# A change to a kernel

A Trainium2 kernel in Tile. Each change is traced through the code before it is run; then its result is given, and at the end why.

## The inputs

From the reference program:

~~~python
kernel_name = 'mk_cond_resid_d1_seqx_r2_c37050'
_drawn_inputs = setup_inputs
def setup_inputs(seed: int=0):
    np.random.seed(seed)
    _w = jnp.asarray
    def _rec_inputs():
        import jax
        import jax.numpy as jnp
        _rk = jax.random.key(seed)
        x = 7.22e-05 + 1 * jax.random.normal(jax.random.fold_in(_rk, 1), (8, 512, 1024), jnp.float32)
        _lenS = 512 - jax.random.randint(jax.random.fold_in(_rk, 7), (8,), 0, max(1, 512 // 4) + 1, jnp.int32)
        _lenS2 = 512 - jax.random.randint(jax.random.fold_in(_rk, 8), (8,), 0, max(1, 512 // 4) + 1, jnp.int32)
        cond_2048 = jax.random.bernoulli(jax.random.fold_in(_rk, 11), 0.5063, (8, 1024)).astype(jnp.float32)
        return (x, cond_2048)
    x, cond_2048 = _rec_inputs()
    def _L0_cond_setup():
        import jax, jax.numpy as jnp
        import numpy as np
        NH = 8
        NEG = -1e+30
        key = jax.random.key(seed)
        k1, k2, k3, k4 = jax.random.split(key, 4)
        B, D, T = (4, 512, 1024)
        x = jax.random.normal(k1, (B, D, T), dtype=jnp.float32)
        mask = jax.random.randint(k2, (B, T), 0, 2).astype(jnp.float32)
        lim = float(np.sqrt(6.0 / (D + D)))
        Wq = jax.random.uniform(k3, (D, D), dtype=jnp.float32, minval=-lim, maxval=lim)
        Wo = jax.random.uniform(k4, (D, D), dtype=jnp.float32, minval=-lim, maxval=lim)
        return {'x': x, 'mask': mask, 'Wq': Wq, 'Wo': Wo}
    _L0_cond_all = _L0_cond_setup()
    _L0_cond_in = {k: v for k, v in _L0_cond_all.items() if k in ('Wq', 'Wo')}
    del _L0_cond_all
    return {'x': x, 'cond_2048': cond_2048, 'L0_cond_Wq': _L0_cond_in['Wq'], 'L0_cond_Wo': _L0_cond_in['Wo']}
def setup_inputs(seed=0):
    import zlib
    import numpy as np
    out = dict(_drawn_inputs(seed))
    spreads = {}
    factors = {}
    for name, (base, spread) in spreads.items():
        noise = np.random.default_rng([zlib.crc32(name.encode()), seed]).standard_normal(out[name].shape)
        drawn = base * np.exp(spread * noise) if base else spread * noise
        out[name] = jnp.asarray(drawn.astype(out[name].dtype))
    for name, factor in factors.items():
        out[name] = (out[name] * factor).astype(out[name].dtype)
    return out
~~~

## The kernel

This version passes the check below. Parts that the changes do not touch are left out, as marked.

~~~python
import math
from collections import defaultdict, deque
from contextlib import ExitStack
import concourse.bass as bass
import concourse.tile as tile
from concourse import mybir
from concourse.masks import make_identity
from concourse._compat import with_exitstack
F32 = mybir.dt.float32
I32 = mybir.dt.int32
BF16 = mybir.dt.bfloat16
AF = mybir.ActivationFunctionType
ALU = mybir.AluOpType
AX = mybir.AxisListType
PSUM = bass.MemoryType.PSUM
# ... lines 16 to 19 left out
Q = 32
SHORT = 544
LONG = 576
TINY = 1e-26
@with_exitstack
def attention_of_all_tokens(ctx, tc, x, mask, out, ident, wqT, woT):
    nc = tc.nc
    B, D, T = x.shape
    P = 128
    DK = D // NH
    SCALE = 1.0 / math.sqrt(DK)
    ND = D // P
    NT = T // P
# ... lines 33 to 35 left out
    A = P // Q
    sb = ctx.enter_context(tc.tile_pool(name="gsb", bufs=2))
    ps = ctx.enter_context(tc.tile_pool(name="gps", bufs=2, space=PSUM))
    dr = ctx.enter_context(tc.tile_pool(name="gdr", bufs=2, space=DRAM))
    def bank(name):
        return ps.tile([P, NB], F32, tag="t", name=name, bufs=4)
    xs, cqs, ncs, npens = {}, {}, {}, {}
    def load_batch(b):
        xs[b] = []
        for c in range(ND):
            xt = sb.tile([P, T], F32, tag="x", name=f"x_{b}_{c}", bufs=ND)
# ... lines 47 to 64 left out
    def prep_tasks(b, pr):
        nm = f"{b}_{pr}"
        qT = sb.tile([P, T], F32, tag="qT", name=f"qT_{nm}", bufs=1)
        def project(n):
            cols = slice(n * NB, (n + 1) * NB)
            pq = bank(f"pq_{nm}_{n}")
            for dc in range(ND):
                nc.tensor.matmul(
                    pq,
                    wqT[:, dc, pr * P : (pr + 1) * P],
                    xs[b][dc][:, cols],
                    start=(dc == 0),
                    stop=(dc == ND - 1),
                )
            nc.scalar.copy(qT[:, cols], pq)
            if n < NN - 1:
                return
            for h in range(2):
                rows = slice(h * DK, (h + 1) * DK)
                q2 = sb.tile([P, T], F32, tag="q2", name=f"q2_{nm}_{h}", bufs=3)
                nc.sync.dma_start(q2[0:DK, :], qT[rows, :])
                nc.sync.dma_start(q2[DK:P, 0:NB], qT[rows, NB:T])
                nc.sync.dma_start(q2[DK:P, NB:T], qT[rows, 0:NB])
                k2 = sb.tile([P, NB], F32, tag="k2", name=f"k2_{nm}_{h}", bufs=3)
                nc.gpsimd.tensor_tensor(k2, q2[:, 0:NB], ncs[b], ALU.mult)
                q2s[b, pr, h], k2s[b, pr, h] = q2, k2
# ... lines 91 to 100 left out
        if (b, pr) not in vds:
# ... lines 102 to 109 left out
    es, rs, sums, ris, tes, rbs, cTs, avs = {}, {}, {}, {}, {}, {}, {}, {}
    def scores(u):
        b, pr, h, c = u
        nm = "%d_%d_%d_%d" % u
        q2, k2 = q2s[b, pr, h], k2s[b, pr, h]
        s = ps.tile([P, T], F32, tag="s", name=f"s_{nm}")
        for r in range(2):
            at = (c * P + r * NB) % T
            nc.tensor.matmul(
                s[:, r * NB : (r + 1) * NB],
                q2[r * DK : (r + 1) * DK, at : at + P],
                k2[r * DK : (r + 1) * DK, :],
                start=True,
                stop=True,
            )
        if c == 0:
            sums[b, pr, h] = sb.tile([P, NT], F32, tag="sum", name=f"sum_{nm}")
            rs[b, pr, h] = sb.tile([P, T // Q, NT, Q], F32, tag="r", name=f"r_{nm}")
        e = sb.tile([P, T], F32, tag="e", name=f"e_{nm}", bufs=3)
        least = sb.tile([P, 1], F32, tag="least", name=f"least_{nm}", bufs=4)
        nc.vector.tensor_tensor_reduce(
            e, s, npens[b], cqs[b][:, c : c + 1], BIG, ALU.add, ALU.min, least
        )
        nc.scalar.activation(
            e, e, AF.Exp, bias=least, scale=-1.0, accum_out=sums[b, pr, h][:, c : c + 1]
        )
        es[u] = e
    def turn(u):
        b, pr, h, c = u
        nc.vector.transpose(
            rs[b, pr, h][:, :, c, :], es.pop(u).rearrange("p (b j) -> p b j", j=Q)
        )
# ... lines 142 to 144 left out
    def shares(head):
        b, pr, h = head
        nm = "%d_%d_%d" % head
        ri = ris.pop(head)
        pt = bank(f"pr_{nm}")
# ... lines 150 to 152 left out
        row = dr.tile([NT, P], F32, tag="row", name=f"row_{nm}")
# ... lines 154 to 160 left out
    def attend(head, part):
        b, pr, h = head
        nm = "%d_%d_%d" % head
# ... lines 164 to 180 left out
        rows = slice(h * DK, (h + 1) * DK)
# ... lines 182 to 208 left out
    def output(b, ec, n):
        nm = f"{b}_{ec}_{n}"
# ... lines 211 to 213 left out
        po = bank(f"po_{nm}")
# ... lines 215 to 229 left out
    with tc.manual_schedule():
# ... lines 231 to 236 left out
        last = None
        for i in range(len(heads) + 1):
            head = heads[i] if i < len(heads) else None
            before = heads[i - 1] if i else None
            if head:
                b, pr, h = head
                if h == 0:
                    nxt = order.index((b, pr)) + 1
# ... lines 245 to 249 left out
            for s in range(NT // 2):
                for c in (2 * s, 2 * s + 1):
# ... lines 252 to 257 left out
                    last = (*head, c) if head else None
# ... lines 259 to 271 left out
def attention_of_kept_tokens(ctx, tc, x, mask, wq, wo, out, ident, wqT, woT, verdict, flag):
    nc = tc.nc
    B, D, T = x.shape
    P = 128
    DK = D // NH
    SCALE = 1.0 / math.sqrt(DK)
    ND = D // P
    NT = T // P
    NB = 512
    NN = T // NB
    A = P // Q
    NQ = 4
    G16 = D // Q
    TQ = T // A
    KQ = TQ // Q
# ... lines 287 to 289 left out
    NC = -(-LONG // P)
    LAST = NC - 1
    LP = LAST * P
    W = NC * P
    assert LP < SHORT <= LP + Q and LONG == LP + DK and DK == P // 2
    NK = KH = END = 0
    sizes, places = [], []
    heads = [slice(h * DK, (h + 1) * DK) for h in range(2)]
    def fit_to(n):
        nonlocal NK, KH, END
        NK, KH, END = n, n // 2, n - LP
        assert DK % END == 0
        sizes[:] = [P] * LAST + [END]
        places[:] = [slice(END + c * P, END + (c + 1) * P) for c in range(LAST)] + [slice(0, END)]
    sb = ctx.enter_context(tc.tile_pool(name="fsb", bufs=2))
    ps = ctx.enter_context(tc.tile_pool(name="fps", bufs=2, space=PSUM))
    dr = ctx.enter_context(tc.tile_pool(name="fdr", bufs=2, space=DRAM))
    keep = ctx.enter_context(tc.tile_pool(name="keep", bufs=1))
    within = keep.tile([P, Q], F32, name="within")
    key = keep.tile([P, NC], F32, name="key")
    kept = keep.tile([P, B], F32, name="kept")
    origin = keep.tile([P, NT], I32, name="origin")
    block_origin = keep.tile([P, B, KQ], I32, name="block_origin")
    pads = keep.tile([P, B, NC], F32, name="pads")
    pens = keep.tile([P, B, NC], F32, name="pens")
    blanks = keep.tile([P, B, NC], F32, name="blanks")
    low = keep.tile([P, 2, LAST], F32, name="low")
    lowest = keep.tile([P, Q], F32, name="lowest")
    sums = [keep.tile([P, 2, NC], F32, name=f"sums_{i}") for i in range(2)]
    ris = [keep.tile([P, Q], F32, name=f"ris_{i}") for i in range(2)]
    turned = keep.tile([B * A, KQ, B * A], F32, name="turned")
    tick = keep.tile([1, 1], F32, name="tick")
    seen = {}
    ranks = dr.tile([B * A, TQ], F32, name="ranks", bufs=1)
    rows_of_x = [dr.tile([T + 1, D], F32, name=f"xd_{b}", bufs=1) for b in range(B)]
    def bank(name, tag="t"):
        return ps.tile([P, NB], F32, tag=tag, name=name, bufs=2)
    weights = {}
    xs, xbars, xins, xcs, searches = {}, {}, {}, {}, {}
    stores = [[], []]
    homes_of_x = [keep.tile([P, G16, TQ], F32, name=f"x_{i}") for i in range(XB)]
    for b in range(B):
        xs[b] = homes_of_x[b % XB]
    def by_quarter(t, a):
        return t.rearrange("(g f) (a n) -> a f g n", f=Q, a=A)[a]
    def load_half(b, r):
        cols = slice(r * TQ // 2, (r + 1) * TQ // 2)
        for a in range(A):
# ... lines 338 to 347 stand in the diff
        )
# ... lines 349 to 358 stand in the diff
        if i == 0:
            xbars[b] = sb.tile([P, G16], F32, tag="xbar", name=f"xbar_{b}")
        cols = slice(i * ND, (i + 1) * ND)
        nc.vector.tensor_reduce(xbars[b][:, cols], xs[b][:, cols, :], axis=AX.X, op=ALU.add)
    def place_ranks(b):
        if b:
            rank = sb.tile([P, T], F32, tag="rank", name=f"rank_{b}", bufs=1)
        else:
            rank = ps.tile([P, 2, NB], F32, tag="s", name="rank_0").rearrange("p r n -> p (r n)")
        found = sb.tile([P, NC], F32, tag="found", name=f"found_{b}")
        if b:
            source = sb.tile([P, NC], I32, tag="source", name=f"source_{b}")
        else:
            source = keep.tile([P, NC], I32, name="source_0")
        searches[b] = rank, found, source
    def load_ranks(b, queue=None):
        place_ranks(b)
        (queue or nc.sync).dma_start(
# ... lines 377 to 379 left out
    def search(b, i, by_sign=False):
        rank, found, source = searches[b]
        junk = sb.tile([P, T], BF16, tag="junk", name=f"junk_{b}_{i}", bufs=1)
        col = slice(i, i + 1)
        n = T - i * P
        if by_sign:
# ... lines 386 to 393 left out
            nc.vector.tensor_scalar(
                source[:, col], found[:, col], 0.5, i * P + n / 2, ALU.mult, ALU.add
            )
            return
        nc.vector.tensor_scalar(
            junk[:, :n], rank[:, i * P :], key[:, col], 0.0, ALU.is_le, ALU.add, accum_out=found[:, col]
        )
        nc.vector.tensor_scalar(source[:, col], found[:, col], float(i * P), None, ALU.add)
# ... lines 402 to 408 stand in the diff
        if i == 0:
            xins[b] = []
        xin = sb.tile([P, D], F32, tag="xin", name=f"xin_{b}_{i}", bufs=NC)
        nc.gpsimd.indirect_dma_start(
            out=xin[:n, :],
            out_offset=None,
            in_=rows_of_x[b],
            in_offset=bass.IndirectOffsetOnAxis(ap=searches[b][2][:n, i : i + 1], axis=0),
        )
        xins[b].append(xin)
    def place_tokens(b):
        if b not in xcs:
            xcs[b] = sb.tile([P, ND, NK + 1], F32, tag="xc", name=f"xc_{b}", bufs=2)
    def collect(b, i, tag="t", copy=None):
# ... lines 423 to 425 left out
        pt = bank(f"xc_{b}_{i}", tag)
        for d in range(ND):
            nc.tensor.transpose(
                pt[:, d * n : (d + 1) * n], xin[:n, d * P : (d + 1) * P], ident[:n, :n]
            )
        (copy or nc.vector.tensor_copy)(
            xcs[b][:, :, i * P : i * P + n],
            pt[:, : ND * n].rearrange("p (d n) -> p d n", d=ND),
        )
    def put_mean(b):
        place_tokens(b)
        pm = bank(f"mean_{b}")
# ... lines 438 to 441 left out
        nc.vector.tensor_scalar(xcs[b][:, :, NK], pm[:, :ND], 1.0 / T, None, ALU.mult)
    qTs, qms, vs, tops, biases, shares = {}, {}, {}, {}, {}, {}
    def project(pair, hf):
        b, pr = pair
        nm = f"{b}_{pr}"
        if hf == 0:
            qTs[pair] = sb.tile([P, W], F32, tag="qT", name=f"qT_{nm}", bufs=2)
        qT = qTs[pair]
        n = KH + hf
        pq = bank(f"pq_{nm}_{hf}")
        for d in range(ND):
            nc.tensor.matmul(
                pq[:, :n],
                wqT[:, d, pr * P : (pr + 1) * P],
                xcs[b][:, d, hf * KH : hf * KH + n],
                start=(d == 0),
                stop=(d == ND - 1),
            )
        note(nc.scalar.copy(qT[:, hf * KH : (hf + 1) * KH], pq[:, :KH]))
        if hf == 1:
            nc.scalar.copy(
                qT[:, NK:W].rearrange("p (r k) -> p r k", k=END),
                pq[:, KH - END : KH].unsqueeze(1).to_broadcast([P, (W - NK) // END, END]),
            )
            qms[pair] = sb.tile([P, 1], F32, tag="qm", name=f"qm_{nm}", bufs=4)
            nc.vector.tensor_copy(qms[pair], pq[:, KH : KH + 1])
    def turn_values(pair, last):
        nm = "%d_%d" % pair
# ... lines 470 to 473 left out
        at, n = (LAST, 1) if last else (0, LAST)
        pt = bank(f"v_{nm}_{at}")
# ... lines 476 to 483 left out
    def square(pair):
        sq = sb.tile([P, NC, P], F32, tag="sq", name="sq_%d_%d" % pair, bufs=1)
        nc.scalar.activation(sq, vs[pair], AF.Square)
        return sq
    def top_of(pair, sq):
        nm = "%d_%d" % pair
        lengths = sb.tile([P, 2 * NC], F32, tag="len", name=f"len_{nm}")
        nc.vector.tensor_reduce(
# ... lines 492 to 494 left out
            op=ALU.add,
# ... lines 496 to 498 left out
    def bias_of(pair):
        b, pr = pair
        nm = f"{b}_{pr}"
        pt = bank(f"top_{nm}")
        nc.tensor.transpose(pt[:, :P], tops.pop(pair).to_broadcast([P, P]), ident)
        m = sb.tile([P, 1], F32, tag="m", name=f"m_{nm}")
        note(nc.vector.tensor_reduce(m, pt[:, :P], axis=AX.X, op=ALU.max))
        nc.vector.tensor_scalar(m, m, -SCALE, None, ALU.mult)
        biases[pair] = sb.tile([P, NC], F32, tag="bias", name=f"bias_{nm}")
        nc.vector.tensor_scalar(biases[pair], pens[:, b, :], m, None, ALU.add)
    def blank_share(pair):
        b, pr = pair
        nm = f"{b}_{pr}"
        share = sb.tile([P, NC], F32, tag="share", name=f"share_{nm}")
        nc.scalar.activation(share, biases[pair], AF.Exp)
        nc.vector.tensor_tensor(share, share, blanks[:, b, :], ALU.mult)
        nc.vector.tensor_tensor(share, pads[:, b, :], share, ALU.subtract)
        shares[pair] = share
    es, rbs, plain, cTs, avs, begun = {}, {}, {}, {}, {}, set()
    reader = [None, None]
# ... lines 519 to 529 stand in the diff
                    for r in range(2):
                        to = slice(r * DK, (r + 1) * DK)
                        at = c * P + r * DK
                        nc.tensor.matmul(
                            s[h][to, hf, :KH],
                            qT[heads[h], at : at + DK],
                            qT[heads[h], hf * KH : (hf + 1) * KH],
# ... lines 537 to 545 stand in the diff
                    to = slice(hf * DK, (hf + 1) * DK)
                    nc.tensor.matmul(
                        s[to, h, :KH],
                        qT[heads[h], LP : LP + DK],
                        qT[heads[h], hf * KH : (hf + 1) * KH],
# ... lines 551 to 557 stand in the diff
                of[h],
                AF.Exp,
                bias=biases[pair][:, c : c + 1],
                scale=SCALE,
                accum_out=acc[:, h, c : c + 1],
            )
        es[pair, c] = e
    def weigh(pair, c, cross):
        v, e = vs[pair], es[pair, c]
        first = (pair, c) not in begun
        begun.add((pair, c))
        if c == 0 and first:
            avs[pair] = [bank("av_%d_%d_%d" % (*pair, hf), "av") for hf in range(2)]
        for r in range(2):
            rows = slice(r * DK, (r + 1) * DK)
            hf = r ^ cross
            for h in range(2):
                mm = nc.tensor.matmul(
                    avs[pair][hf][heads[h], :KH],
                    v[rows, c, heads[h]],
                    e[rows, h, hf, :] if c < LAST else e[rows, h, :],
                    start=(c == 0 and first),
                    stop=(c == LAST),
                )
                if reader[1]:
                    tc.add_manual_dep(mm.ins, reader[1], behind, reason="other row tiles' banks")
# ... lines 584 to 594 stand in the diff
        weigh(pair, c - 1, cross)
    def place_contexts(pair):
        cTs[pair] = sb.tile([P, NK], F32, tag="cT", name="cT_%d_%d" % pair, bufs=2 * ND - 1)
        return cTs[pair]
    def end_values(pair):
        cT = place_contexts(pair)
        for hf, av in enumerate(avs.pop(pair)):
            nc.scalar.copy(cT[:, hf * KH : (hf + 1) * KH], av[:, :KH])
    def end_values_last(pair):
        cT = place_contexts(pair)
        for hf, av in enumerate(avs.pop(pair)):
            cols = slice(hf * KH, (hf + 1) * KH)
            nc.vector.tensor_tensor(cT[:, cols], av[:, :KH], plain[pair][:, cols], ALU.mult)
        nc.vector.tensor_copy(cT[:, NK - 1 : NK], qms.pop(pair))
    def spread(pair, inv):
        rb = sb.tile([P, W], F32, tag="rb", name="rb_%d_%d" % pair)
        rbs[pair] = rb.rearrange("p (c a j) -> p a c j", a=A, j=Q)
        plain[pair] = rb
        for at, n in ((0, LAST), (LAST, 1)):
            pt = bank("rb_%d_%d" % (pair[1], at))
            for i in range(n):
                for h in range(2):
                    nc.tensor.matmul(
                        pt[h * DK : (h + 1) * DK, i * P : (i + 1) * P],
                        inv[:, h, at + i : at + i + 1].to_broadcast([P, DK]),
                        ident,
# ... lines 621 to 623 left out
            nc.scalar.copy(rb[:, at * P : (at + n) * P], pt[:, : n * P])
    def inverses(pair):
        b, pr = pair
        acc, ri = sums[pr % 2], ris[pr % 2]
        nc.vector.tensor_tensor(
            acc, acc, shares.pop(pair).unsqueeze(1).to_broadcast([P, 2, NC]), ALU.add
# ... lines 630 to 637 left out
        b, pr = pair
# ... lines 639 to 642 left out
        row = dr.tile([P, Q], F32, tag="row", name=f"row_{b}_{pr}")
# ... lines 644 to 649 left out
    def sum_last(pair):
        rb = rbs[pair]
        end = rb[:, 0, LAST, :]
        nc.vector.tensor_tensor(end, end, rb[:, A // 2, LAST, :], ALU.add)
# ... lines 654 to 656 left out
    def contexts(pair):
        sum_last(pair)
        cT, rb = cTs[pair], rbs.pop(pair)
        full = cT[:, :LP].rearrange("p (c a j) -> p a c j", a=A, j=Q)
        nc.vector.tensor_tensor(full, full, rb[:, :, :LAST, :], ALU.mult)
        nc.vector.tensor_tensor(cT[:, LP:], cT[:, LP:], rb[:, 0, LAST, :END], ALU.mult)
        nc.vector.tensor_copy(cT[:, NK - 1 : NK], qms.pop(pair))
    ods, gs, wholes, pos = {}, {}, {}, {}
    def place_outputs(b):
        if b not in ods:
            ods[b] = dr.tile([NK, D], F32, tag="od", name=f"od_{b}")
        return ods[b]
    def output(b, i, k, of=2):
        n = sizes[i]
        parts = P // n
        w = D // parts
        if k == 0:
            pos[b, i] = bank(f"po_{b}_{i}")
        po = pos[b, i]
        for pr in range(k * ND // of, (k + 1) * ND // of):
            for j in range(parts):
                nc.tensor.matmul(
                    po[j * n : (j + 1) * n, :w],
                    cTs[b, pr][:, i * P : i * P + n],
                    woT[:, pr, j * w : (j + 1) * w],
                    start=(pr == 0),
                    stop=(pr == ND - 1),
                )
        if k + 1 < of:
            return
# ... lines 687 to 723 stand in the diff
                block_origin[a * Q : (a + 1) * Q, :, :],
                turned.rearrange("t k (b a) -> t b k a", a=A)[:, :, :, a],
            )
        by_chunk = turned[:, :, (B - 1) * A : B * A].rearrange("t (h k) a -> t k a h", h=2)
        for k in range(A):
            nc.vector.tensor_copy(
# ... lines 730 to 732 left out
    def fetch(b, i, at):
        hold(at)
        g = sb.tile([P, D], F32, tag="g", name=f"g_{b}_{i}", bufs=GB)
        nc.gpsimd.indirect_dma_start(
            out=g,
            out_offset=None,
            in_=ods[b],
# ... lines 740 to 742 left out
    def finish_block(b, i):
        whole = sb.tile([P, G16, Q], F32, tag="whole", name=f"whole_{b}_{i}", bufs=2)
        nc.vector.transpose(whole, gs.pop((b, i)).rearrange("p (g f) -> p g f", f=Q))
        part = xs[b][:, :, i * Q : (i + 1) * Q]
        nc.gpsimd.tensor_tensor(part, whole, part, ALU.add)
        n = KQ // 2
        if (i + 1) % n == 0:
            cols = slice((i + 1 - n) * Q, (i + 1) * Q)
            def store():
                for a in range(A):
                    nc.sync.dma_start(
                        by_quarter(out[b], a)[:, :, cols], xs[b][a * Q : (a + 1) * Q, :, cols]
                    )
            stores[0].append(store)
    def load_last():
        xs[B] = homes_of_x[B % XB].rearrange("p (d r) n -> p d (r n)", d=ND)
        for d in range(ND):
            nc.sync.dma_start(xs[B][:, d, :], x[B - 1, d * P : (d + 1) * P, :])
    def fetch_last(b):
        for i in range(NT):
            tag, bufs = ("xin", NC) if i < NT - GB else ("g", GB)
            g = sb.tile([P, D], F32, tag=tag, name=f"g_{b}_{i}", bufs=bufs)
            rows = min(NK, END + (i + 1) * P)
# ... lines 766 to 772 stand in the diff
    def finish_tokens(b, i):
        xr = xs[B][:, :, i * P : (i + 1) * P]
        pt = bank(f"o_{b}_{i}", ("t", "av")[i % 2])
        for d in range(ND):
            cols = slice(d * P, (d + 1) * P)
            nc.tensor.transpose(pt[:, cols], gs[b, i][:, cols], ident)
        nc.vector.tensor_tensor(xr, pt.rearrange("p (d t) -> p d t", d=ND), xr, ALU.add)
# ... lines 780 to 782 left out
    def issue_stores():
        for store in stores[1]:
            store()
        stores[1] = stores[0]
        stores[0] = []
    pairs = [(b, pr) for b in range(B) for pr in range(ND)]
    def load_weights(w, nm, queue=None):
        ws = []
        for e in range(ND):
            t = sb.tile([P, D], F32, tag="g", name=f"{nm}_{e}", bufs=GB)
            (queue or nc.sync).dma_start(t, w[e * P : (e + 1) * P, :])
            ws.append(t)
        return ws
    def load_wo():
        weights["wo"] = load_weights(wo, "wo")
    def turn_weights(wT, nm, d, tag="t"):
        pt = bank(f"{nm}_t{d}", tag)
        for e in range(ND):
            nc.tensor.transpose(
                pt[:, e * P : (e + 1) * P], weights[nm][e][:, d * P : (d + 1) * P], ident
            )
        nc.scalar.copy(wT[:, d, :], pt)
    def early():
# ... lines 806 to 813 stand in the diff
        upto = sb.tile([P, 3, TQ], F32, tag="e", name="upto", bufs=4)
        order = upto[:, 2, :]
        at = keep.tile([P, 2], F32, name="at")
        fold = keep.tile([P, 1], F32, name="fold")
        before = keep.tile([BA, B, A], F32, name="before")
        same = keep.tile([BA, B], F32, name="same")
# ... lines 820 to 831 left out
        count(order, [[1, TQ]], 0)
# ... lines 833 to 837 left out
        nc.gpsimd.tensor_copy(before, same.unsqueeze(2).to_broadcast([BA, B, A]))
        where(before, before, [[A, B], [1, A]], ALU.is_gt, 0, -1)
        count(key, [[P, NC]], 1)
        for ri in ris:
            nc.gpsimd.memset(ri, 1.0)
        nc.vector.tensor_scalar(at, at, fold, None, ALU.add)
# ... lines 844 to 846 left out
        spread = sb.tile([BA, 3, TQ], F32, tag="e", name="spread", bufs=4)
        odd = spread[:, 2, :]
        nc.vector.tensor_reduce(totals[:, 0:1], mrow, axis=AX.X, op=ALU.add)
# ... lines 850 to 853 left out
        pt = bank("mcol_t")
# ... lines 855 to 859 left out
        nc.scalar.copy(mcol, pt[:, : 2 * BA])
        pr = bank("rank_t")
        for h in range(2):
            nc.tensor.matmul(
                pr[:BA, :TQ], mcol[:, h * BA : (h + 1) * BA], upto[:, h, :], start=(h == 0), stop=False
            )
        nc.tensor.matmul(
            pr[:BA, :TQ], before.rearrange("p b a -> p (b a)"), spread[:, 0, :], start=False, stop=True
        )
        pk = bank("kept_t", "av")
        nc.tensor.matmul(pk[:, 0:B], spread[:, 0, :P], same, start=True, stop=True)
        nc.tensor.matmul(pk[:, B : B + 1], spread[:, 1, :P], ones[:, 0:1], start=True, stop=True)
        rank = keep.tile([BA, TQ], F32, name="rank_row")
        nc.scalar.copy(rank, pr[:BA, :TQ])
# ... lines 874 to 876 left out
        for a in range(A):
            nc.tensor.matmul(
                searches[0][0][:, a * TQ : (a + 1) * TQ],
                ident[:BA, a : a + 1].to_broadcast([BA, P]),
# ... lines 881 to 886 left out
        nc.vector.tensor_scalar(most[:, 1:2], pk[:, B : B + 1], float(T), None, ALU.mult)
        nc.vector.tensor_scalar(key[DK:P, LAST:NC], key[DK:P, LAST:NC], float(-DK), None, ALU.add)
        seen["between"] = keep.tile([P, NC], F32, name="between")
        nc.vector.tensor_scalar(seen["between"], key, 0.5, None, ALU.add)
        nc.vector.tensor_reduce(most[:, 0:1], kept, axis=AX.X, op=ALU.max)
        nc.vector.tensor_tensor(most[:, 0:1], most[:, 0:1], most[:, 1:2], ALU.add)
        nc.vector.tensor_scalar(verdict, most[:, 0:1], float(2 * T), None, ALU.min)
# ... lines 894 to 910 stand in the diff
        seen["zero"] = sb.tile([1, D], F32, tag="oc", name="zero", bufs=OB)
        nc.gpsimd.memset(seen["zero"], 0.0)
        for b in range(B):
            end_rows(b)
        for b in range(B):
            nc.vector.tensor_scalar(pads[:, b, :], key, kept[:, b : b + 1], None, ALU.is_ge)
        nc.vector.tensor_scalar(pens, pads, NEG, None, ALU.mult)
        for i in range(ND):
            add_features(0, i)
    def count_blanks():
        for c in range(LAST):
            nc.vector.tensor_scalar(blanks[:, :, c], kept, -1.0, float(NK), ALU.mult, ALU.add)
        nc.vector.tensor_scalar(
            blanks[:DK, :, LAST], kept[:DK, :], -1.0, float(KH), ALU.mult, ALU.add
        )
        nc.vector.tensor_scalar(blanks[:DK, :, LAST], blanks[:DK, :, LAST], 0.0, None, ALU.max)
        nc.vector.tensor_scalar(
            blanks[DK:P, :, LAST], kept[DK:P, :], -1.0, float(NK), ALU.mult, ALU.add
        )
        nc.vector.tensor_scalar(
            blanks[DK:P, :, LAST], blanks[DK:P, :, LAST], float(KH), None, ALU.min
        )
    def place_all():
        mrow, rank = seen["mrow"], seen["rank"]
        homes = sb.tile([B * A, 2, TQ], F32, tag="oc", name="homes", bufs=OB)
        home, wrap = homes[:, 0, :], homes[:, 1, :]
        seen["home"] = home
        nc.vector.tensor_scalar(home, rank, float(-NK), None, ALU.add)
# ... lines 939 to 944 left out
        nc.vector.tensor_scalar(home, home, float(NK - 1 + END), None, ALU.add)
        nc.vector.tensor_scalar(wrap, home, float(NK), float(-NK), ALU.is_ge, ALU.mult)
        nc.vector.tensor_tensor(home, home, wrap, ALU.add)
    def turn_places():
        nc.vector.transpose(turned, seen["home"].rearrange("p (t k) -> p k t", k=KQ))
    def plan():
        todo = defaultdict(list)
        held = {}
        def put(b, pr, c, task, *args, rank=0):
            todo[b, pr, c].append((rank, task, args))
        def squares(pair):
            turn_values(pair, True)
            held[pair] = square(pair)
        def bias_and_share(pair):
            bias_of(pair)
# ... lines 960 to 967 stand in the diff
            put(b, pr, 4, bias_and_share, ahead, rank=6.5)
        for n in range(1, B):
            b = n - 2
            if n == 1:
                finds = [(0, 0, 0), (0, 0, 1), (0, 0, 1), (0, 1, 2), (0, 1, 4)]
                turns = [(0, 0, 2), (0, 0, 4), (0, 1, 0), (0, 1, 1)]
                feats = [(0, 1, 2), (0, 1, 4), (0, 2, 0), (0, 2, 1)]
                takes = [(0, 1, 3), (0, 1, 3), (0, 1, 4), (0, 2, 0), (0, 2, 1)]
                mean = (0, 2, 4)
                turned = [(0, 2, 2), (0, 2, 2), (0, 2, 4), (0, 2, 4), (0, 2, 4)]
            else:
                put(b, 1, 3, load_ranks, n)
                put(b, 2, 0, load_half, n, 0)
                put(b, 3, 0, load_half, n, 1)
                finds = [(b, 3, 1), (b, 3, 2), (b, 3, 4), (b + 1, 0, 1), (b + 1, 0, 4)]
# ... lines 983 to 992 stand in the diff
                put(*feats[i], add_features, n, i, rank=8)
            for i in range(NC):
                put(*finds[i], search, n, i, rank=8)
                put(*takes[i], gather, n, i, (takes[i][:2], takes[i][2]), rank=2)
                put(*turned[i], collect, n, i, rank=6)
            put(*mean, put_mean, n, rank=5.5)
        for b in range(B - 1):
            nxt = b + 1
            if b < B - 2:
                for i in range(LAST):
                    first = (nxt, i, 4) if i == 0 else (nxt, i, 3)
                    then = (nxt, 1, 0) if i == 0 else (nxt, i, 4)
                    put(*first, output, b, i, 0, rank=6)
                    put(*then, output, b, i, 1, rank=4.5 if i == 0 else 6)
                put(nxt, 3, 2, output, b, LAST, 0, 1, rank=6)
                slots = [(0, 0), (0, 1), (0, 2), (0, 3), (0, 4), (1, 0), (1, 1), (1, 2)]
                ends = [(0, 4), (1, 0), (1, 1), (1, 2), (1, 4), (2, 0), (2, 1), (2, 2)]
                slots = [(nxt + 1, *at) for at in slots]
                ends = [(nxt + 1, *at) for at in ends]
            else:
                put(nxt, 0, 4, output, b, 0, 0, 1, rank=6)
                put(nxt, 1, 2, output, b, LAST, 0, 1, rank=6)
# ... lines 1015 to 1030 stand in the diff
        put(0, 3, 0, place_all, rank=8)
        put(0, 3, 0, turn_places, rank=8.1)
        put(0, 3, 1, place_blocks, rank=8)
        return todo
    def late(n):
        fit_to(n)
        ods.clear()
        begun.clear()
        reader[:] = None, None
        for i in range(NC):
# ... lines 1041 to 1043 left out
        nc.gpsimd.tensor_copy(xs[1][:, 0, 0:1], xins[0][LAST - 1][:, 0:1])
        for r in range(2):
            load_half(1, r)
        put_mean(0)
        for i in range(NC):
            collect(0, i, ("t", "av")[i % 2], nc.scalar.copy)
        for hf in range(2):
# ... lines 1051 to 1056 stand in the diff
        todo = plan()
        inv = None
        for p, pair in enumerate(pairs):
            b, pr = pair
            before = pairs[p - 1] if p else None
            final = p + 1 == len(pairs)
            for c in range(NC):
                scores(pair, c)
                weigh_behind(pair, before, c)
                if c == 0 and before:
                    end_values(before)
                    if final:
                        inv = inverses(before)
                    else:
                        invert(before)
# ... lines 1072 to 1075 left out
                if final and c == 1:
                    spread(before, inv)
                    contexts(before)
                if before and not final and c == 3 and pr and b:
                    contexts(before)
                for rank, task, args in tasks:
                    if 5 <= rank < 8:
                        task(*args)
                if before and not final and c == 3 and not (pr and b):
                    contexts(before)
                for rank, task, args in tasks:
                    if rank >= 8:
                        task(*args)
# ... lines 1089 to 1102 stand in the diff
        )
        nc.vector.tensor_reduce(worst[:, 1:2], lowest, axis=AX.X, op=ALU.min)
        nc.vector.tensor_tensor(worst[:, 0:1], worst[:, 0:1], worst[:, 1:2], ALU.min)
        pt = bank("worst_t")
        nc.tensor.transpose(pt[:1, :P], worst[:, 0:1], ident)
        one = sb.tile([1, 1], F32, tag="one", name="one")
# ... lines 1109 to 1115 stand in the diff
    return early, late
@with_exitstack
def turn_all_weights(ctx, tc, weights, ident):
    nc = tc.nc
    P, ND, D = weights[0][1].shape
    sb = ctx.enter_context(tc.tile_pool(name="wsb", bufs=2 * ND))
    ps = ctx.enter_context(tc.tile_pool(name="wps", bufs=2, space=PSUM))
    for k, (w, wT) in enumerate(weights):
        rows = []
        for e in range(ND):
            t = sb.tile([P, D], F32, tag="w", name=f"w_{k}_{e}")
            nc.sync.dma_start(t, w[e * P : (e + 1) * P, :])
            rows.append(t)
        for d in range(ND):
            pt = ps.tile([P, D], F32, tag="wt", name=f"wt_{k}_{d}")
            for e in range(ND):
                nc.tensor.transpose(
                    pt[:, e * P : (e + 1) * P], rows[e][:, d * P : (d + 1) * P], ident
                )
            nc.scalar.copy(wT[:, d, :], pt)
@with_exitstack
def kernel_body(
# ... lines 1138 to 1141 left out
    wq: bass.AP,
    wo: bass.AP,
    out: bass.AP,
):
    nc = tc.nc
    B, D, T = x.shape
    P = 128
    ND = D // P
    const = ctx.enter_context(tc.tile_pool(name="const", bufs=1))
    ident = const.tile([P, P], F32, name="ident")
    wqT = const.tile([P, ND, D], F32, name="wqT")
    woT = const.tile([P, ND, D], F32, name="woT")
# ... lines 1154 to 1171 left out
def kernel(**inputs):
# ... lines 1173 to 1179 left out
    for name in _INS:
        a = _np.ascontiguousarray(inputs[name])
        arrays[f"in_{name}_dram"] = a
        args.append(nc.dram_tensor(f"in_{name}_dram", a.shape, _mybir.dt.from_np(a.dtype), kind="ExternalInput").ap())
    for i, (shape, dtype) in enumerate(_OUTS):
        dt = _mybir.dt.from_np(_np.dtype(dtype))
        args.append(nc.dram_tensor(f"out_{i}_dram", shape, dt, kind="ExternalOutput").ap())
# ... lines 1187 to 1191 left out
~~~

## The check

Each version is built for the chip and then run in the instruction-level simulator with its race detector on. The run must end, and the outputs must be finite and agree with the reference within bounds. A version can fail by a data race, a semaphore race, a deadlock, NaN or inf, wrong values, a read of memory that it has not written, or a refusal by the build. The simulator fills memory that was never written with NaN and refuses most reads of bytes that still belong to an earlier tile. Tile gives a tile its slot at its first write; tiles of one tag take their slots in the order in which the code first writes them, while other ready work may be reordered; a deadlock over slots is found when the kernel is built. The race detector takes semaphore waits and drains, with what follows from them, as order. Queue order serves between TensorE's matmuls and transposes, except in the row-tile case below; on another engine it does not order a compute instruction's write after an earlier compute instruction's read, whatever the distance. It also counts as data races, when nothing orders them, two engines on one PSUM bank and 32-partition quadrant, reads included; two matmuls from different row tiles of one tiling mode into one bank and quadrant; and two Pool instructions in which different Q7 cores both read or both write the same 16 partitions, the cores being counted from each operand's start partition. A wait on an engine's compute instruction covers its earlier compute instructions. Most reads of SBUF or PSUM bytes last written under another tensor's name are refused, padding included.

## Change 1, to the kernel above

~~~diff
--- before.py
+++ after.py
@@ -338,10 +338,31 @@
             nc.sync.dma_start(
                 xs[b][a * Q : (a + 1) * Q, :, cols], by_quarter(x[b], a)[:, :, cols]
             )
-    def turn(b, i, now=False):
+    def load_first(g):
+        queue = nc.scalar if g % 3 == 2 else nc.sync
+        queue.dma_start(
+            xs[0][:, g, :], x[0, g * Q : (g + 1) * Q, :].rearrange("f (a n) -> a f n", a=A)
+        )
+    def turn_first():
         n = TQ // NQ
-        tag, bufs = ("e", 4) if b == 0 and i > 1 else ("xt", 2)
-        xt = sb.tile([P, n // Q, D], F32, tag=tag, name=f"xt_{b}_{i}", bufs=bufs)
+        tags = (("xt", 2), ("xt", 2), ("e", 4), ("e", 4))
+        xts = [
+            sb.tile([P, n // Q, D], F32, tag=tag, name=f"xt_0_{i}", bufs=bufs)
+            for i, (tag, bufs) in enumerate(tags)
+        ]
+        to = rows_of_x[0][:T, :].rearrange("(p k) c -> p k c", p=P)
+        for h in range(2):
+            gs_of = slice(h * G16 // 2, (h + 1) * G16 // 2)
+            for i, xt in enumerate(xts):
+                nc.vector.transpose(
+                    xt.rearrange("p k (g f) -> p k g f", f=Q)[:, :, gs_of, :],
+                    xs[0][:, gs_of, i * n : (i + 1) * n].rearrange("p g (k t) -> p k g t", t=Q),
+                )
+                if h:
+                    nc.sync.dma_start(to[:, i * n // Q : (i + 1) * n // Q, :], xt)
+    def turn(b, i):
+        n = TQ // NQ
+        xt = sb.tile([P, n // Q, D], F32, tag="xt", name=f"xt_{b}_{i}", bufs=2)
         nc.vector.transpose(
             xt.rearrange("p k (g f) -> p k g f", f=Q),
             xs[b][:, :, i * n : (i + 1) * n].rearrange("p g (k t) -> p k g t", t=Q),
@@ -349,10 +370,7 @@
         def store():
             to = rows_of_x[b][:T, :].rearrange("(p k) c -> p k c", p=P)
             nc.sync.dma_start(to[:, i * n // Q : (i + 1) * n // Q, :], xt)
-        if now:
-            store()
-        else:
-            stores[1].append(store)
+        stores[1].append(store)
     def end_rows(b):
         nc.gpsimd.dma_start(rows_of_x[b][T : T + 1, :], seen["zero"])
     def add_features(b, i):
@@ -402,7 +420,8 @@
     def hold(at):
         if at:
             pair, c = at
-            nc.gpsimd.tensor_copy(tick, sums[pair[1] % 2][0:1, 0, c : c + 1])
+            e = es[pair, c]
+            nc.gpsimd.tensor_copy(tick, e[0:1, 0, 0, 0:1] if c < LAST else e[0:1, 0, 0:1])
     def gather(b, i, at=None):
         hold(at)
         n = sizes[i]
@@ -519,11 +538,10 @@
     behind = mybir.DependencyInfo(mybir.DependencyClass.Sync, mybir.DependencyReason.DATA)
     def note(read):
         reader[0] = reader[0] or read.ins.name
-    def scores(pair, c):
+    raw = {}
+    def products(pair, c):
         qT, nm = qTs[pair], "%d_%d_%d" % (*pair, c)
-        acc = sums[pair[1] % 2]
         if c < LAST:
-            e = sb.tile([P, 2, 2, KH], F32, tag="e", name=f"e_{nm}", bufs=4)
             s = [ps.tile([P, 2, NB], F32, tag="s", name=f"s_{nm}_{h}") for h in range(2)]
             for hf in range(2):
                 for h in range(2):
@@ -537,9 +555,8 @@
                             start=True,
                             stop=True,
                         )
-            of = [t[:, :, :KH] for t in s]
+            raw[pair, c] = [t[:, :, :KH] for t in s]
         else:
-            e = sb.tile([P, 2, KH], F32, tag="el", name=f"el_{nm}")
             s = ps.tile([P, 2, NB], F32, tag="s", name=f"s_{nm}")
             for h in range(2):
                 for hf in range(2):
@@ -551,7 +568,17 @@
                         start=True,
                         stop=True,
                     )
-            of = [s[:, h, :KH] for h in range(2)]
+            raw[pair, c] = [s[:, h, :KH] for h in range(2)]
+    def scores(pair, c):
+        if (pair, c) not in raw:
+            products(pair, c)
+        of = raw.pop((pair, c))
+        nm = "%d_%d_%d" % (*pair, c)
+        acc = sums[pair[1] % 2]
+        if c < LAST:
+            e = sb.tile([P, 2, 2, KH], F32, tag="e", name=f"e_{nm}", bufs=4)
+        else:
+            e = sb.tile([P, 2, KH], F32, tag="el", name=f"el_{nm}")
         for h in range(2):
             nc.scalar.activation(
                 e[:, h],
@@ -584,11 +611,12 @@
                     reader[1] = None
     def weigh_behind(pair, before, c):
         cross = c in (2, 4)
+        if c == 0 and not before:
+            return
         reader[1], reader[0] = reader[0], None
         if c == 0:
-            if before:
-                weigh(before, LAST - 1, cross)
-                weigh(before, LAST, cross)
+            weigh(before, LAST - 1, cross)
+            weigh(before, LAST, cross)
             return
         if c > 1:
             weigh(pair, c - 2, cross)
@@ -687,37 +715,42 @@
         od = place_outputs(b)
         oc = sb.tile([P, D], F32, tag="oc", name=f"oc_{b}_{i}", bufs=OB)
         nc.scalar.copy(oc[:, :w], po[:, :w])
-        for j in range(parts):
-            nc.gpsimd.dma_start(od[places[i], j * w : (j + 1) * w], oc[j * n : (j + 1) * n, :w])
+        nc.gpsimd.dma_start(od[places[i], :].rearrange("n (j w) -> j n w", j=parts), oc[:, :w])
     partials = {}
     def begin_output(b, i):
         n = sizes[i]
+        parts = P // n
+        w = D // parts
         po = bank(f"pa_{b}_{i}")
         for pr in range(ND - 1):
-            nc.tensor.matmul(
-                po[:n, :],
-                cTs[b, pr][:, i * P : i * P + n],
-                woT[:, pr, :],
-                start=(pr == 0),
-                stop=(pr == ND - 2),
-            )
+            for j in range(parts):
+                nc.tensor.matmul(
+                    po[j * n : (j + 1) * n, :w],
+                    cTs[b, pr][:, i * P : i * P + n],
+                    woT[:, pr, j * w : (j + 1) * w],
+                    start=(pr == 0),
+                    stop=(pr == ND - 2),
+                )
         pa = sb.tile([P, D], F32, tag="xin", name=f"pa_{b}_{i}", bufs=NC)
-        note(nc.scalar.copy(pa[:n, :], po[:n, :]))
+        note(nc.scalar.copy(pa[:, :w], po[:, :w]))
         partials[i] = pa
     def end_output(b, i, tag):
         n = sizes[i]
+        parts = P // n
+        w = D // parts
         od = place_outputs(b)
         po = bank(f"po_{b}_{i}", tag)
-        nc.tensor.matmul(
-            po[:n, :],
-            cTs[b, ND - 1][:, i * P : i * P + n],
-            woT[:, ND - 1, :],
-            start=True,
-            stop=True,
-        )
+        for j in range(parts):
+            nc.tensor.matmul(
+                po[j * n : (j + 1) * n, :w],
+                cTs[b, ND - 1][:, i * P : i * P + n],
+                woT[:, ND - 1, j * w : (j + 1) * w],
+                start=True,
+                stop=True,
+            )
         oc = sb.tile([P, D], F32, tag="oc", name=f"oc_{b}_{i}", bufs=OB)
-        nc.vector.tensor_tensor(oc[:n, :], po[:n, :], partials[i][:n, :], ALU.add)
-        nc.sync.dma_start(od[places[i], :], oc[:n, :])
+        nc.vector.tensor_tensor(oc[:, :w], po[:, :w], partials[i][:, :w], ALU.add)
+        nc.sync.dma_start(od[places[i], :].rearrange("n (j w) -> j n w", j=parts), oc[:, :w])
     def place_blocks():
         for a in range(A):
             nc.vector.tensor_copy(
@@ -766,7 +799,7 @@
             nc.gpsimd.indirect_dma_start(
                 out=g,
                 out_offset=None,
-                in_=ods[b],
+                in_=ods[b][:rows, :],
                 in_offset=bass.IndirectOffsetOnAxis(ap=origin[:, i : i + 1], axis=0),
             )
             gs[b, i] = g
@@ -806,8 +839,8 @@
         BA = B * A
         mrow = keep.tile([BA, TQ], F32, name="mrow")
         nc.sync.dma_start(mrow, mask.rearrange("b (a n) -> (b a) n", a=A))
-        for r in range(2):
-            load_half(0, r)
+        for g in range(G16):
+            load_first(g)
         make_identity(nc, ident)
         ones = keep.tile([BA, P], F32, name="ones")
         nc.gpsimd.memset(ones, 1.0)
@@ -894,17 +927,12 @@
         nc.vector.tensor_reduce(
             within, ident.rearrange("p (a f) -> p f a", a=A), axis=AX.X, op=ALU.add
         )
-        for i in range(NQ):
-            turn(0, i, True)
-            if i == 1:
-                weights["wq"] = load_weights(wq, "wq")
+        turn_first()
+        weights["wq"] = load_weights(wq, "wq")
         for i in range(NC):
             search(0, i, True)
         for d in range(ND):
             turn_weights(wqT, "wq", d, ("t", "av")[d % 2])
-        warm = bank("warm")
-        for i in range(6):
-            nc.tensor.matmul(warm, ident, wqT[:, i % ND, :], start=True, stop=True)
         nc.vector.memset(low, 1.0)
         nc.vector.memset(lowest, 1.0)
         nc.vector.memset(flag, 1)
@@ -960,8 +988,9 @@
             blank_share(pair)
         for p, (b, pr) in enumerate(pairs[:-1]):
             ahead = pairs[p + 1]
-            put(b, pr, 0, project, ahead, 0, rank=5)
-            put(b, pr, 1, project, ahead, 1, rank=5)
+            if p:
+                put(b, pr, 0, project, ahead, 0, rank=5)
+            put(b, pr, 1 if p else 0, project, ahead, 1, rank=5)
             put(b, pr, 2, turn_values, ahead, False, rank=5)
             put(b, pr, 3, squares, ahead, rank=5)
             put(b, pr, 4, lambda pair: top_of(pair, held.pop(pair)), ahead, rank=0)
@@ -983,10 +1012,10 @@
                 turns = [(b, 2, 4), (b, 3, 0), (b + 1, 0, 0), (b + 1, 0, 1)]
                 feats = [(0, 2), (1, 0), (1, 1), (2, 1)]
                 feats = [(b + 1, *at) for at in feats]
-                takes = [(0, 3), (0, 4), (1, 0), (1, 1), (1, 2)]
+                takes = [(0, 3), (0, 4), (1, 3), (1, 4), (1, 4)]
                 takes = [(b + 1, *at) for at in takes]
                 mean = (b + 1, 2, 2)
-                turned = [(1, 2), (1, 2), (2, 2), (2, 2), (2, 0)]
+                turned = [(1, 2), (1, 2), (2, 2), (2, 2), (2, 1)]
                 turned = [(b + 1, *at) for at in turned]
             for i in range(NQ):
                 put(*turns[i], turn, n, i, rank=8)
@@ -1015,16 +1044,16 @@
                 put(nxt, 1, 3, output, b, 1, 0, 1, rank=6)
                 put(nxt, 1, 4, output, b, 2, 0, 1, rank=6)
                 put(nxt, 2, 3, output, b, 3, 0, 1, rank=6)
-                slots = [(nxt, 2, 4)] + [(nxt, 3, (i + 1) // 2) for i in range(NT - 1)]
-                ends = [(nxt, 3, c) for c in (1, 2, 3, 4, 4)]
+                slots = [(nxt, 2, 4)] * 2 + [(nxt, 3, i // 2) for i in range(NT - 2)]
+                ends = [(nxt, 3, 1 + i // 2) for i in range(NT)]
             for i in range(NT):
                 put(*slots[i], fetch, b, i, (slots[i][:2], slots[i][2]), rank=3)
             for i, at in enumerate(ends):
                 put(*at, finish_block, b, i, rank=8)
         last = B - 1
         put(last, 1, 3, load_last)
-        for i in range(NC):
-            put(last, 3, (1, 2, 3, 4, 4)[i], begin_output, last, i, rank=7)
+        for i in range(LAST - 1):
+            put(last, 3, 1 + i, begin_output, last, i, rank=7)
         for d in range(ND):
             put(0, 3, 3 + d // 2, turn_weights, woT, "wo", d, rank=7)
         put(0, 2, 1, load_wo)
@@ -1051,6 +1080,8 @@
             project(pairs[0], hf)
         turn_values(pairs[0], False)
         turn_values(pairs[0], True)
+        products(pairs[0], 0)
+        project(pairs[1], 0)
         top_of(pairs[0], square(pairs[0]))
         bias_of(pairs[0])
         blank_share(pairs[0])
@@ -1089,14 +1120,14 @@
                 issue_stores()
         last = pairs[-1]
         weigh_behind(None, last, 0)
+        begin_output(B - 1, LAST - 1)
         spread(last, inverses(last))
+        begin_output(B - 1, LAST)
+        issue_stores()
         sum_last(last)
         end_values_last(last)
-        for j, i in enumerate((0, LAST, *range(1, LAST))):
+        for j, i in enumerate((LAST, *range(LAST))):
             end_output(B - 1, i, ("t", "av")[j % 2])
-        for i in range(5, NT):
-            finish_block(B - 2, i)
-        issue_stores()
         worst = sb.tile([P, 2], F32, tag="worst", name="worst")
         nc.vector.tensor_reduce(
             worst[:, 0:1], low.rearrange("p h c -> p (h c)"), axis=AX.X, op=ALU.min
@@ -1109,7 +1140,6 @@
         nc.vector.tensor_reduce(one, pt[:1, :P], axis=AX.X, op=ALU.min)
         nc.vector.tensor_scalar(one, one, TINY, None, ALU.is_lt)
         nc.vector.tensor_copy(flag, one)
-        issue_stores()
         fetch_last(B - 1)
         for i in range(NT):
             finish_tokens(B - 1, i)
~~~

### Trace

1. The hunks in order.
 - `load_first`: 16 loads into `xs[0]` on the sync and scalar queues. `turn_first`: tags `xt` and `e`, transposes by halves of `g`. `turn` loses `now`.
 - `hold` reads `es[pair, c]` instead of `sums`.
 - `scores` is split into `products` (PSUM tag `s`) and the exponentials, joined by the dict `raw`.
 - `weigh_behind` returns at once for `c == 0 and not before`, before it touches `reader`.
 - The `output` and `end_output` stores are now each one DMA through `"n (j w) -> j n w"`; `partials` (tag `xin`) gets packed columns.
 - `fetch_last` reads `ods[b][:rows, :]`.
 - `early` uses the new loaders and drops the `warm` matmuls.
 - `plan`: for p = 0, `project(ahead, 0)` is dropped and `project(ahead, 1)` moves from c = 1 to c = 0. `takes`, `turned`, `slots`, `ends` and the `begin_output` slots move.
 - `late`: `products(pairs[0], 0)` and `project(pairs[1], 0)` run ahead; the tail is reordered.

2. Loads. `xs[0][:, g, :]` is [128, 256]; the source is [4, 32, 256] with partition a*32+f, the same token and feature placement as `by_quarter`. The DRAM side has three dims against the SBUF side's two; whether the builder asks for equal shapes is not printed, so no finding rests on it. The same holds for `oc[:, :w]` against [parts, n, w]. Element order agrees: row j*n+m of `oc` goes to row m, columns j*w onward.

3. `turn_first`. n = 64, so each `xt` is [128, 2, 512] and each half transposes [128, 2, 8, 32] from the same shape. Is any half unwritten when the DMA reads it? The DMA is issued under `if h`, after h = 0 wrote groups 0-7 and h = 1 wrote groups 8-15. Tag `e` has four slots: `upto`, `spread`, `xt_0_2`, `xt_0_3`. No wait on a later release arises, and this closes.

4. `hold`. At slot (b, pr, c) `scores(pair, c)` is the first call, and it ends with `es[pair, c] = e`. The read `e[0:1, 0, 0, 0:1]` lies in the h = 0 exponential; for c = 4 the `el` tile is 3-D and takes `e[0:1, 0, 0:1]`. Both are written before the Pool read.

5. Slots of tag `g` in the late fetches. New: blocks 0,1 at (2,4), 2,3 at (3,0), 4,5 at (3,1), where `finish_block` 0,1 follow at rank 8. The peak is six live tiles, and again six at (3,2) (blocks 2 to 7). The old schedule held blocks 2 to 7 at (3,3) as well, so the demand on `GB` does not grow.

6. `fetch_last`. A token of block i has rank at most (i+1)*128-1, so a kept one sits at most at row END+(i+1)*128-1, or below END after the wrap. Dropped tokens go to END-1 by `NK - 1 + END` with the wrap. All are inside `rows`. The chunk that holds rows 0 to END is LAST, and every fetch includes those rows, so the DRAM dependency covers its store.

7. `products` ahead of the loop. `raw[(pairs[0], 0)]` is filled and then popped by `scores`; it takes the two `s` tiles, and the next use of the tag is c = 1, after both exponentials are issued. `qT` has two slots for pairs 0 and 1. No cycle.

8. `reader`, the guard of `weigh`. With `rows = slice(r * DK, ...)` and DK = 64, r selects the row tile; `hf = r ^ cross` selects the bank. `cross` is true at c = 2 and 4. So at c = 1, row tile 0 writes `avs[0]` and row tile 64 writes `avs[1]`; at c = 2 they are exchanged, into the same partitions `heads[h]` and the same columns. The Trainium skill (PSUM) says different row tiles may not access one bank at once and that software must synchronise them. The only explicit order is `tc.add_manual_dep(mm.ins, reader[1], behind, ...)`, a wait on a read of a PE result issued after the earlier weighing.

9. The old trip, p = 0. Slot 0's `project(ahead, 0)` notes a copy. c = 1 shifts it and clears `reader[0]`; W1 is `weigh(pair, 0)`. Slot 1's `project(ahead, 1)` runs on PE after W1 and its ScalarE copy is noted. At c = 2, `reader[1]` is that copy. Waiting for it covers W1, since PE work before the projection is covered.

10. The new trip, p = 0.
 - Preamble: `project(pairs[0], 0)` sets `reader[0]`, and later notes keep it through `reader[0] or ...`.
 - c = 0: the early return leaves it. Slot 0's `project(ahead, 1)` notes, but the stale name stays.
 - c = 1: `reader[1]` is the preamble copy and `reader[0]` is None. W1 consumes it; `reader[1] = None`.
 - Slot 1 tasks for pair (0, 0): p = 0 puts `project` only at 0, `turn_values` at 2, `squares` at 3 and the bias at 4. For n = 1, `finds` puts two `search` calls at (0, 0, 1), which are VectorE work. `takes`, `turns`, `feats` and `turned` name no (0, 0, 1). Nothing there calls `note`.
 - c = 2: `reader[1], reader[0] = reader[0], None` gives None, so `if reader[1]:` adds no dependency.

11. Does another wait order W1 before the c = 2 weighing, W2? The PE order is `products(1)`, W1, `products(2)`, W2. `products(2)` waits for the exponentials of c = 1 to free the `s` tiles. Those wait for `products(1)`, which precedes W1, so the wait does not reach W1. W2's operands `e` come from the exponentials of c = 0 and c = 1, with the same limit. The slot 0 projection also precedes W1. No evacuation of `av` happens until `end_values` at the next pair's c = 0. Tile itself leaves two TensorE writes to queue order, which does not serve across row tiles.

12. Could the left-out lines 1072-1075 supply a PE read? They stand where `tasks` is formed and the ranks under 5 are run; their content is not shown. The lists put by `plan` are printed and hold no PE task for that slot. `scores` and `weigh` have no `note` either.

13. Other pairs: for p > 0, slot 1 still has `project(ahead, 1)`, so c = 2 is guarded there. The last pair has no `ahead` and receives `begin_output(last, 0)` at c = 1, which notes its copy. Only pair (0, 0) is exposed.

14. The remaining tail: `begin_output` writes `pa[:, :w]`, and `end_output` reads the same `partials[i][:, :w]`, with every partition covered by the parts loop. This closes.

15. Weighing. The unguarded exchange of row tiles at c = 2 of pair (0, 0) is met on every schedule: W1's row tile 64 and W2's row tile 0 both write `avs[1]`, with only queue order between them. The unseen shape rule of the DMAs in step 2 is a lesser, undecided risk of a refusal. The forecast is a data race between matmuls of different row tiles in one PSUM bank.

Verdict before the run: it fails with a data race (chance of passing: 10 in 100).

### Result

The version failed with a data race.

~~~text
PsumBankConflict: PSUM bank conflict (core 0): PE WRITE(av_0_0_1_464) and the earlier PE WRITE(av_0_0_1_464) both use PSUM bank 2, partitions 0-31, and nothing orders them: the earlier instruction is PE instruction #92 and engine PE is only synchronized with PE instructions through #89. PSUM collision: two Tensor Engine matmuls from different row tiles (stationary operands at SBUF partitions 64 and 0, tiling mode 64x64) write the same PSUM bank quadrant (partitions 0-63 and 0-63) without ordering. The PE array runs different row tiles of one tiling mode concurrently; on trn2 this is NRT error 1004 (PSUM_COLLISION) at 4 or more fp32 columns per matmul and silently wrong sums at 1-2 columns.
Prior Instruction I-467 :  PE Matmult out=[dt.float32@av_0_0_1_464_set:[[512, 64], [1, 272]]] in=[dt.float32@e_0_0_0_435_set+69904:[[1088, 64], [1, 272]], dt.float32@v_0_0_391_set+40960:[[640, 64], [1, 64]]] start_tensor_calc=True stop_tensor_calc=False tile_size=(64, 64) tile_position=(64, 0) 
Current Instruction I-488 :  PE Matmult out=[dt.float32@av_0_0_1_464_set:[[512, 64], [1, 272]]] in=[dt.float32@e_0_0_0_435_set+272:[[1088, 64], [1, 272]], dt.float32@v_0_0_391_set:[[640, 64], [1, 64]]] start_tensor_calc=False stop_tensor_calc=False tile_size=(64, 64) tile_position=(0, 0) 
~~~

## Trying a fix

Step 10 found it: `av_0_0_1` is `avs[1]`, I-467 is W1's row tile 64, I-488 is W2's row tile 0, and the wait reaches #89, short of #92. The tail repeats the slip: slot 4 of the last pair lost `begin_output`, leaving the final weighing without a noted read.

~~~diff
--- before.py
+++ after.py
@@ -991,5 +991,5 @@
             if p:
                 put(b, pr, 0, project, ahead, 0, rank=5)
-            put(b, pr, 1 if p else 0, project, ahead, 1, rank=5)
+            put(b, pr, 1, project, ahead, 1, rank=5)
             put(b, pr, 2, turn_values, ahead, False, rank=5)
             put(b, pr, 3, squares, ahead, rank=5)
@@ -1120,6 +1120,6 @@
                 issue_stores()
         last = pairs[-1]
+        begin_output(B - 1, LAST - 1)
         weigh_behind(None, last, 0)
-        begin_output(B - 1, LAST - 1)
         spread(last, inverses(last))
         begin_output(B - 1, LAST)
~~~

The projection copy of slot 1 becomes the guard of the c = 2 weighing, and the partial copy issued after the last c = 4 weighing guards the final one. Both follow earlier PE work, so their waits cover it. The bank order changes little, and `cTs` of the first three pairs is ready by then. The build had already accepted the new DMA shapes and slots; what remains is a later race or wrong value that the first stop hid. Chance of passing: 80 in 100.

The patched version stopped with an error in the simulator.

~~~text
ValueError: Out of bounds access - some indices were bigger than the bounds check: 159. The first is 161 as a uint32, in I-7342.
~~~

### A second try, on top of the first

The first fault is gone; another one that it hid now shows. The bound 159 is `rows - 1` in `fetch_last` for block 0 with `SHORT`: END is 32, and 32 + 128 is 160. Index 161 is rank 130 under `NK - 1 + END`. Step 6 took ranks in token order. But `turn` stores column k*32+t of a quarter as row t*8+k, `source` indexes those rows, and `turn_places` splits `home` as `"p (t k) -> p k t"`: ranks run in that row order. So the first 128 tokens lie across all 256 rows of the quarter. The change made the error live by reading `ods[b][:rows, :]`. The repair can bound by whole quarters: at most (i * P // TQ + 1) * TQ ranks precede or lie in block i's quarter. Mending `rows` keeps the narrowed read.

~~~diff
--- before.py
+++ after.py
@@ -796,5 +796,6 @@
             tag, bufs = ("xin", NC) if i < NT - GB else ("g", GB)
             g = sb.tile([P, D], F32, tag=tag, name=f"g_{b}_{i}", bufs=bufs)
-            rows = min(NK, END + (i + 1) * P)
+            TR = T // A
+            rows = min(NK, END + (i * P // TR + 1) * TR)
             nc.gpsimd.indirect_dma_start(
                 out=g,
~~~

Blocks 0 and 1 now read 288 rows with `SHORT` and 320 with `LONG`; the later ones read all NK. The largest index of a kept token is END + 255 in the first quarter, and the wrapped and dropped ones lie below END. The DRAM dependency covers the stores of LAST, 0 and 1. `origin` is filled by left-out lines, likely in natural block order, on which the bound rests. A mistake in values not yet compared remains possible. Chance of passing: 87 in 100.

The patched version passed the check.

The run bears out both diagnoses; the tail swap and the widened `rows` were not tested alone, and the patched version was not run on a chip. The patch cures both faults. It gives up `project` in slot 0, `begin_output` behind the final weighing and some of the narrowed read: with `SHORT`, block 0 reads 288 rows in place of 160, and block 2 all NK in place of 416. Blocks 1 and 3 read what they did in the change. Slot 4's `begin_output` was another place. "lie across all 256 rows" is false: block 0 takes 128 rows, the last being 251. That ranks follow row order, and that 161 is rank 130, rests partly on left-out lines.

## Why change 1 failed

The rule is in the Trainium skill (PSUM) and the first message: different row tiles may not write one bank × quadrant at once, error 1004 at 4 or more fp32 columns; KH is above that. Before the change, `project(ahead, 1)` in slot 1 protected these lines through `note(nc.scalar.copy(...))`, a PE result read behind the weighing. The hazard is real. Whether these two overlap on a chip, with `products(pair, 2)` between them, is not run.

The second fault has its own rule: a sliced table for an indirect read whose bounds check stops the run, as here, must hold every index that can occur. A bound counted over the tokens up to a block's end is sure to hold only if those tokens come first in the order of the ranks. Before the change, `in_=ods[b]` gave the whole table, so `rows` did not limit it.

The trace in hindsight. The forecast was right, by the right cause: step 10, traced through `reader`, decided it, and step 11 showed why the `s` waits do not reach the weighing.

Step 6 is false: "rank at most (i+1)*128-1". For block 0 the row can be 251, so the slice `ods[b][:rows, :]` was a second fault, which the first try's run showed. The patched version counts whole quarters. The rank order itself is in left-out lines.

Step 13 tests only c = 2; c = 3 and 4 lean partly on left-out lines of `turn_values`. Its "Only pair (0, 0) is exposed" is false: by the printed lines the last pair's slot 4 notes nothing, so `weigh_behind(None, last, 0)` finds None as well. The patched version puts `begin_output(B - 1, LAST - 1)` ahead of that call. Step 2's doubt is settled: the check passed with those DMAs.

To carry over. When a change moves a task between schedule slots, check whether some later dependency takes its name from a read that this task left in that slot, and run the first trip and the last by hand: here a moved projection carried the only order between row tiles sharing a PSUM bank. When it narrows a read, count the bound in the order in which the rows are stored.
